# Edge-network phase `edges`: hidden layer built already turned in PSUM, with the pipeline and its semaphores shortened

A Trainium2 kernel in raw Bass, reviewed for correctness before it was run.

## The reference

~~~python
import numpy as np
import jax
import jax.numpy as jnp
def _softmax(x, axis=-1):
    return jax.nn.softmax(x, axis=axis)
def _gelu(x):
    return jax.nn.gelu(x, approximate=True)
def _silu(x):
    return jax.nn.silu(x)
def _sigmoid(x):
    return jax.nn.sigmoid(x)
def _layernorm(x, axis=-1, eps=1e-05):
    m = jnp.mean(x, axis=axis, keepdims=True)
    v = jnp.var(x, axis=axis, keepdims=True)
    return (x - m) / jnp.sqrt(v + eps)
def _scatter_add(tgt, idx, src, axis=0):
    return tgt.at[idx].add(src)
def _segment_sum(src, seg, n):
    return jax.ops.segment_sum(src, seg, n)
kernel_name = 'mk_gnn_resnorm_d2_gnn_r8_6a9ec3'
def setup_inputs(seed: int=0):
    np.random.seed(seed)
    _w = jnp.asarray
    def _rec_inputs():
        import jax
        import jax.numpy as jnp
        _gk = jax.random.key(seed)
        x = -0.000202 + 1 * jax.random.normal(jax.random.fold_in(_gk, 1), (6250, 128), jnp.float32)
        src = jax.random.randint(jax.random.fold_in(_gk, 2), (100000,), 0, 6250, jnp.int32)
        dst = jnp.minimum((6250 * jax.random.uniform(jax.random.fold_in(_gk, 3), (100000,)) ** 2.0).astype(jnp.int32), 49999)
        _o = jnp.argsort(dst, stable=True)
        src = src[_o]
        dst = dst[_o]
        edge_attr_2 = 0.000279007 + 1.00013 * jax.random.normal(jax.random.fold_in(_gk, 11), (100000, 2), jnp.float32)
        edge_attr_8 = 0.000398945 + 1.00003 * jax.random.normal(jax.random.fold_in(_gk, 12), (100000, 8), jnp.float32)
        return (x, src, dst, edge_attr_2, edge_attr_8)
    x, src, dst, edge_attr_2, edge_attr_8 = _rec_inputs()
    def _L0_gnn_setup():
        import jax, jax.numpy as jnp
        import numpy as np
        N = 6250
        E = 100000
        F = 128
        H = 8
        D = F // H
        key = jax.random.key(seed)
        ks = jax.random.split(key, 12)
        s = 0.02
        return {'node_features': jax.random.normal(ks[0], (N, F), dtype=jnp.float32), 'edge_index': jax.random.randint(ks[1], (2, E), 0, N, dtype=jnp.int32), 'attention_mask': jax.random.normal(ks[2], (E, H), dtype=jnp.float32), 'Wq': jax.random.normal(ks[3], (F, F), dtype=jnp.float32) * s, 'bq': jnp.zeros((F,), dtype=jnp.float32), 'Wk': jax.random.normal(ks[4], (F, F), dtype=jnp.float32) * s, 'bk': jnp.zeros((F,), dtype=jnp.float32), 'Wv': jax.random.normal(ks[5], (F, F), dtype=jnp.float32) * s, 'bv': jnp.zeros((F,), dtype=jnp.float32), 'Wo': jax.random.normal(ks[6], (F, F), dtype=jnp.float32) * s, 'bo': jnp.zeros((F,), dtype=jnp.float32)}
    _L0_gnn_all = _L0_gnn_setup()
    _L0_gnn_in = {k: v for k, v in _L0_gnn_all.items() if k in ('Wq', 'bq', 'Wk', 'bk', 'Wv', 'bv', 'Wo', 'bo')}
    del _L0_gnn_all
    def _L1_gnn_setup():
        import jax, jax.numpy as jnp
        import numpy as np
        N_NODES = 6250
        N_EDGES = 75000
        IN_NF = 128
        OUT_NF = 128
        HID = 128
        IN_EF = 2
        def _linear_params(key, fan_in, fan_out):
            kw, kb = jax.random.split(key)
            bound = 1.0 / np.sqrt(fan_in)
            W = jax.random.uniform(kw, (fan_in, fan_out), minval=-bound, maxval=bound, dtype=jnp.float32)
            b = jax.random.uniform(kb, (fan_out,), minval=-bound, maxval=bound, dtype=jnp.float32)
            return (W, b)
        key = jax.random.key(seed)
        ks = jax.random.split(key, 8)
        x = jax.random.normal(ks[0], (N_NODES, IN_NF), dtype=jnp.float32)
        edge_features = jax.random.normal(ks[1], (N_EDGES, IN_EF), dtype=jnp.float32)
        edge_idx = jax.random.randint(ks[2], (2, N_EDGES), 0, N_NODES, dtype=jnp.int64 if jax.config.jax_enable_x64 else jnp.int32)
        eW1, eb1 = _linear_params(ks[3], IN_NF * 2 + IN_EF, HID)
        eW2, eb2 = _linear_params(ks[4], HID, HID)
        nW1, nb1 = _linear_params(ks[5], HID + IN_NF, HID)
        nW2, nb2 = _linear_params(ks[6], HID, OUT_NF)
        return {'x': x, 'edge_features': edge_features, 'edge_idx': edge_idx, 'eW1': eW1, 'eb1': eb1, 'eW2': eW2, 'eb2': eb2, 'nW1': nW1, 'nb1': nb1, 'nW2': nW2, 'nb2': nb2}
    _L1_gnn_all = _L1_gnn_setup()
    _L1_gnn_in = {k: v for k, v in _L1_gnn_all.items() if k in ('eW1', 'eb1', 'eW2', 'eb2', 'nW1', 'nb1', 'nW2', 'nb2')}
    del _L1_gnn_all
    return {'x': x, 'src': src, 'dst': dst, 'edge_attr_2': edge_attr_2, 'edge_attr_8': edge_attr_8, 'L0_gnn_Wq': _L0_gnn_in['Wq'], 'L0_gnn_bq': _L0_gnn_in['bq'], 'L0_gnn_Wk': _L0_gnn_in['Wk'], 'L0_gnn_bk': _L0_gnn_in['bk'], 'L0_gnn_Wv': _L0_gnn_in['Wv'], 'L0_gnn_bv': _L0_gnn_in['bv'], 'L0_gnn_Wo': _L0_gnn_in['Wo'], 'L0_gnn_bo': _L0_gnn_in['bo'], 'L1_gnn_eW1': _L1_gnn_in['eW1'], 'L1_gnn_eb1': _L1_gnn_in['eb1'], 'L1_gnn_eW2': _L1_gnn_in['eW2'], 'L1_gnn_eb2': _L1_gnn_in['eb2'], 'L1_gnn_nW1': _L1_gnn_in['nW1'], 'L1_gnn_nb1': _L1_gnn_in['nb1'], 'L1_gnn_nW2': _L1_gnn_in['nW2'], 'L1_gnn_nb2': _L1_gnn_in['nb2']}
def reference(x, src, dst, edge_attr_2, edge_attr_8, L0_gnn_Wq, L0_gnn_bq, L0_gnn_Wk, L0_gnn_bk, L0_gnn_Wv, L0_gnn_bv, L0_gnn_Wo, L0_gnn_bo, L1_gnn_eW1, L1_gnn_eb1, L1_gnn_eW2, L1_gnn_eb2, L1_gnn_nW1, L1_gnn_nb1, L1_gnn_nW2, L1_gnn_nb2):
    import jax
    import jax.numpy as jnp
    def _L0_gnn_ref(node_features, edge_index, attention_mask, Wq, bq, Wk, bk, Wv, bv, Wo, bo):
        import jax, jax.numpy as jnp
        import numpy as np
        N = 6250
        E = 100000
        F = 128
        H = 8
        D = F // H
        src, dest = (edge_index[0], edge_index[1])
        q = (node_features @ Wq.T + bq).reshape(N, H, D)
        k = (node_features @ Wk.T + bk).reshape(N, H, D)
        v = (node_features @ Wv.T + bv).reshape(N, H, D)
        scores = jnp.sum(q[src] * k[dest], axis=-1) / jnp.sqrt(jnp.float32(D))
        scores = scores + attention_mask
        seg_max = jax.ops.segment_max(scores, src, num_segments=N)
        ex = jnp.exp(scores - seg_max[src])
        seg_sum = jax.ops.segment_sum(ex, src, num_segments=N)
        weights = ex / seg_sum[src]
        weighted = v[src] * weights[:, :, None]
        out = jax.ops.segment_sum(weighted, dest, num_segments=N)
        out = out.reshape(N, F)
        return out @ Wo.T + bo
    def _L1_gnn_ref(x, edge_features, edge_idx, eW1, eb1, eW2, eb2, nW1, nb1, nW2, nb2):
        import jax, jax.numpy as jnp
        import numpy as np
        N_NODES = 6250
        N_EDGES = 75000
        IN_NF = 128
        OUT_NF = 128
        HID = 128
        IN_EF = 2
        def _linear_params(key, fan_in, fan_out):
            kw, kb = jax.random.split(key)
            bound = 1.0 / np.sqrt(fan_in)
            W = jax.random.uniform(kw, (fan_in, fan_out), minval=-bound, maxval=bound, dtype=jnp.float32)
            b = jax.random.uniform(kb, (fan_out,), minval=-bound, maxval=bound, dtype=jnp.float32)
            return (W, b)
        row, col = (edge_idx[0], edge_idx[1])
        edge_in = jnp.concatenate([x[row], x[col], edge_features], axis=-1)
        h = jax.nn.silu(edge_in @ eW1 + eb1)
        edge_feat = jax.nn.silu(h @ eW2 + eb2)
        agg = jax.ops.segment_sum(edge_feat, row, num_segments=x.shape[0])
        node_in = jnp.concatenate([x, agg], axis=-1)
        out = jax.nn.silu(node_in @ nW1 + nb1) @ nW2 + nb2
        return out
    edge_index = jnp.stack([src, dst])
    x = _layernorm(x + _L0_gnn_ref(x, edge_index, edge_attr_8, L0_gnn_Wq, L0_gnn_bq, L0_gnn_Wk, L0_gnn_bk, L0_gnn_Wv, L0_gnn_bv, L0_gnn_Wo, L0_gnn_bo), axis=-1)
    x = _layernorm(x + _L1_gnn_ref(x, edge_attr_2, edge_index, L1_gnn_eW1, L1_gnn_eb1, L1_gnn_eW2, L1_gnn_eb2, L1_gnn_nW1, L1_gnn_nb1, L1_gnn_nW2, L1_gnn_nb2), axis=-1)
    return x
_drawn_inputs = setup_inputs
def setup_inputs(seed=0):
    import zlib
    import numpy as np
    out = dict(_drawn_inputs(seed))
    spreads = {'L0_gnn_bq': (0.0, 0.8),
     'L0_gnn_bk': (0.0, 0.8),
     'L0_gnn_bv': (0.0, 0.1),
     'L0_gnn_bo': (0.0, 0.1)}
    factors = {'edge_attr_2': 8.0,
     'edge_attr_8': 3.83,
     'L0_gnn_Wq': 8.0,
     'L0_gnn_Wk': 8.0,
     'L0_gnn_Wv': 3.018,
     'L1_gnn_eb1': 4.234,
     'L1_gnn_nb1': 4.889}
    for name, (base, spread) in spreads.items():
        noise = np.random.default_rng([zlib.crc32(name.encode()), seed]).standard_normal(out[name].shape)
        drawn = base * np.exp(spread * noise) if base else spread * noise
        out[name] = jnp.asarray(drawn.astype(out[name].dtype))
    for name, factor in factors.items():
        out[name] = (out[name] * factor).astype(out[name].dtype)
    return out
~~~

## The kernel before

This version passed the check below.

Parts that the change does not touch are left out, as marked.

~~~python
from contextlib import ExitStack
import concourse.bass as bass
from concourse import mybir
ALU = mybir.AluOpType
ACT = mybir.ActivationFunctionType
AX_X = mybir.AxisListType.X
F32 = mybir.dt.float32
BF16 = mybir.dt.bfloat16
I32 = mybir.dt.int32
P = 128
N = 6250
E = 100000
F = 128
H = 8
D = F // H
NW = -(-N // P)
NP = NW * P
LAST = N - (NW - 1) * P
ET = 784
LASTE = E - (P - 1) * ET
G = 4
NT = -(-(E // P + NW) // (2 * G)) * 2 * G
SLOTS = NT * P
PAIRS = NT // (2 * G)
R = 16
C_ATTR, C_DST, C_SL, C_ID = 8, 10, 11, 12
WC = NW + 1
NOSLOT = float(1 << 27)
CHUNKS = P // H
CT = NT // CHUNKS
LINE = CT * P
ACC = 4
AROWS = NP + P
ZC = 10
BIG = float(2 ** 100)
EPS = 1e-5
MARK = 1.1
PG = 8
IT = ET // PG
RF = NT // 16
class Ctx:
    pass
def semaphores(nc, stack, names):
    return [stack.enter_context(nc.semaphore(n)) for n in names.split()]
# ... lines 45 to 55 left out
def constants(c):
    nc, k = c.nc, c.stack
    sb = lambda n, s, d: k.enter_context(nc.sbuf_tensor(n, s, d))
# ... lines 59 to 70 left out
    with ExitStack() as t:
        ii = t.enter_context(nc.sbuf_tensor("iota_int", [P, P], I32))
        li = t.enter_context(nc.sbuf_tensor("lane_int", [P, 1], I32))
        lf = t.enter_context(nc.sbuf_tensor("lane_float", [P, 1], F32))
# ... lines 75 to 113 left out
SIDES = ("src", "dst")
# ... lines 115 to 186 left out
def count_nodes(c, e):
# ... lines 188 to 192 left out
    with ExitStack() as t:
        sb = lambda n, s, d: t.enter_context(nc.sbuf_tensor(n, s, d))
# ... lines 195 to 209 left out
        ps_c = t.enter_context(nc.psum_tensor("ps_count", [P, 512], F32))
        ps_n = t.enter_context(nc.psum_tensor("ps_nodes", [P, 512], F32))
        ps_e = t.enter_context(nc.psum_tensor("ps_ends", [P, 512], F32))
        ps_w = [t.enter_context(nc.psum_tensor(f"ps_win{n}", [P, 512], F32)) for n in range(2)]
        HT = NT // 2
# ... lines 215 to 292 left out
def place_and_project(c, e, a):
# ... lines 294 to 302 left out
    with ExitStack() as t:
        sb = lambda n, s, d: t.enter_context(nc.sbuf_tensor(n, s, d))
# ... lines 305 to 328 left out
        pst = t.enter_context(nc.psum_tensor("ps_place_t", [P, PG * P], BF16))
        psg = t.enter_context(nc.psum_tensor("ps_gram", [P, PG * P], F32))
        pss = [t.enter_context(nc.psum_tensor(f"ps_slots{b}", [P, 512], F32)) for b in range(2)]
        pstab = t.enter_context(nc.psum_tensor("ps_table", [P, 512], F32))
        psx = t.enter_context(nc.psum_tensor("ps_qkv", [P, 512], F32))
# ... lines 334 to 550 left out
NG = NT // G
RING = 4
# ... lines 553 to 583 left out
def score(c):
# ... lines 585 to 591 left out
    SG = 2 * G
    GH = SG * H
    NS = NT // SG
    with ExitStack() as t:
        sb = lambda n, s, d: t.enter_context(nc.sbuf_tensor(n, s, d))
# ... lines 597 to 604 left out
        psq = [t.enter_context(nc.psum_tensor(f"ps_q{b}", [P, 1024], F32)) for b in range(2)]
        pst = t.enter_context(nc.psum_tensor("ps_oht", [P, 1024], BF16))
        psl = t.enter_context(nc.psum_tensor("ps_line", [P, 512], F32))
        psi = t.enter_context(nc.psum_tensor("ps_ids", [P, 512], F32))
# ... lines 609 to 721 left out
def softmax(c):
# ... lines 723 to 726 left out
    QUARTERS = 4
    QL = LINE // QUARTERS
    with ExitStack() as t:
        sb = lambda n, s, d: t.enter_context(nc.sbuf_tensor(n, s, d))
# ... lines 731 to 744 left out
        ps_sh = t.enter_context(nc.psum_tensor("ps_shift", [P, 512], F32))
        ps_h = t.enter_context(nc.psum_tensor("ps_heads", [P, 512], F32))
        ps_c = t.enter_context(nc.psum_tensor("ps_carry", [P, 512], F32))
        s, pen = c.sc, c.pen
        CARRIES = 4
# ... lines 750 to 846 left out
def weigh(c):
    nc = c.nc
    names = ("we_onehot we_turned we_onehot_t we_v we_dst we_away we_row we_same we_contrib we_merged we_first "
             "we_pick we_index we_out")
    (s_oh, s_tr, s_oht, s_v, s_dst, s_away, s_row, s_same, s_con, s_mrg, s_first, s_pick, s_idx, s_out) = semaphores(
        nc, c.sems, names)
    s_sent = semaphores(nc, c.stack, "we_sent0 we_sent1 we_sent2 we_sent3")
    s_turn, s_added, s_pad = semaphores(nc, c.sems, "we_scatter_turn we_sum_free we_padded")
    s_inv, s_weight, s_first_turned, s_kept = semaphores(
        nc, c.sems, "we_inverse we_weight we_first_turned we_weight_kept")
    CP = 256
    GH = G * H
    total = c.tab[:, :, :].rearrange("p j n -> p (j n)")[:, 0:2 * LINE].bitcast(F32)
    with ExitStack() as t:
        sb = lambda n, s, d: t.enter_context(nc.sbuf_tensor(n, s, d))
# ... lines 862 to 872 left out
        pst = t.enter_context(nc.psum_tensor("ps_we_oht", [P, 1024], BF16))
        psw = pst[:, G * P:G * P + 2 * P].bitcast(F32)
        psv = [t.enter_context(nc.psum_tensor(f"ps_v{b}", [P, 512], F32)) for b in range(2)]
        psd = t.enter_context(nc.psum_tensor("ps_dst_row", [P, 512], F32))
        psm = [t.enter_context(nc.psum_tensor(f"ps_merged{b}", [P, G * CP], F32)) for b in range(2)]
        merged = [psm[b][:, :].rearrange("p (k c) -> p k c", c=CP) for b in range(2)]
        with nc.Block() as block:
            @block.gpsimd
            def _(pool):
                def scatter(g, r):
                    pool.wait_ge(s_out, g + 1)
                    pool.wait_ge(s_idx, g + 1)
                    pool.sem_inc(s_turn, 1)
                    for k in range(G):
# ... lines 887 to 894 left out
            def _(dve):
                dve.tensor_copy(con[:, :, :, F], c.mark[:, 0:1].unsqueeze(2).to_broadcast([P, 2, G])).then_inc(s_pad, 1)
                def inverse(g, r):
                    if r == 0:
                        cols = bass.ds(g * GH, P)
                        dve.reciprocal(total[:, cols], total[:, cols]).then_inc(s_inv, RING)
                def divide(g, r):
                    if r == 0:
# ... lines 903 to 905 left out
                        dve.tensor_tensor(share[:, :], c.sc[:, cols], total[:, cols], ALU.mult).then_inc(s_weight, RING)
                def front(g, r):
                    wait_count(dve, s_tr, g - 1)
                    rec = c.rec[:, bass.ds(g * G, G), :]
                    lane_onehot(dve, c, g * G, G, oh[:, r % 2]).then_inc(s_oh, 1)
                    wait_count(dve, s_same, g - RING + 1)
                    dve.tensor_copy(dst[:, r, :], rec[:, :, C_DST]).then_inc(s_dst, 1)
# ... lines 913 to 935 left out
                def choose(g, r):
                    b = r % 2
                    dve.wait_ge(s_first, g + 1)
                    dve.tensor_tensor(pick[:, b, :], first[:, b, :], away[:, r, :], ALU.mult).then_inc(s_pick, 1)
                def index(g, r):
                    b = r % 2
                    dve.wait_ge(s_pick, g + 1)
                    for k in range(G):
                        wait_count(dve, s_sent[k], 16 * (g - RING + 1))
                    dve.tensor_scalar(idx[:, r, :], pick[:, b, :], c.trash[:, 0:1], None, ALU.add).then_inc(s_idx, 1)
                def step(g, r):
                    for by, work in ((-2, test), (-1, alike), (-2, choose), (2, front), (-2, index), (-1, weighed),
# ... lines 948 to 955 left out
            def _(act):
                def weights(g):
                    act.activation(c.sc[:, bass.ds(g * GH, P)], psw, ACT.Copy).then_inc(s_kept, RING)
                def turned(g, r):
                    act.wait_ge(s_tr, g + 1)
                    if r == RING - 1 and group_at(g, r, 1)[2]:
                        weights(g + 1)
                    wait_count(act, s_v, g - 1)
                    act.activation(oht[:, r % 2].rearrange("p k n -> p (k n)"), pst[:, 0:G * P],
                                   ACT.Copy).then_inc(s_oht, 1)
                def leave(g, r):
                    act.wait_ge(s_mrg, g + 1)
                    for k in range(G):
                        wait_count(act, s_sent[k], 16 * (g - RING + 1))
                    wait_count(act, s_first, g - RING + 1)
                    act.activation(rows[:, r], merged[r % 2][:, :, 0:F + 1], ACT.Copy).then_inc(s_out, 1)
                def step(g, r):
                    for by, work in ((0, turned), (-2, leave)):
# ... lines 974 to 980 left out
            def _(pe):
                pe.wait_ge(s_pad, 1)
                def turn_weights(g):
                    pe.wait_ge(s_weight, g + RING)
                    return pe.transpose(psw, share[:, :], c.ident[:, :])
                turn_weights(0).then_inc(s_first_turned, 1)
                pe.wait_ge(s_kept, RING)
                def turn(g, r):
                    b = r % 2
                    pe.wait_ge(s_oh, g + 1)
                    wait_count(pe, s_oht, g)
                    if r == RING - 1 and group_at(g, r, 1)[2]:
                        turn_weights(g + 1)
                    for k in range(G):
                        ins = pe.transpose(pst[:, k * P:(k + 1) * P], oh[:, b, :, k], c.identb[:, :])
                    ins.then_inc(s_tr, 1)
                def rows_of(g, r):
                    pe.wait_ge(s_dst, g + 1)
# ... lines 999 to 1003 left out
                def values(g, r):
                    b = r % 2
                    win = load_windows(pe, c, c.pe_regs, "src", g)
                    pe.wait_ge(s_oht, g + 1)
                    wait_count(pe, s_con, g - 1)
                    for k in range(G):
# ... lines 1010 to 1028 left out
def collect(c):
    nc = c.nc
    s_add, s_tr, s_out = semaphores(nc, c.sems, "co_added co_turned co_sums")
    s_in = semaphores(nc, c.sems, "co_in0 co_in1")
    with ExitStack() as t:
        sb = lambda n, s, d: t.enter_context(nc.sbuf_tensor(n, s, d))
# ... lines 1035 to 1037 left out
        ps = [t.enter_context(nc.psum_tensor(f"ps_co{b}", [P, 512], F32)) for b in range(2)]
        with nc.Block() as block:
# ... lines 1040 to 1048 left out
            def _(dve):
                def add(g, b):
                    m = batch_size(g) * F
                    rows = lambda n: cin[:, b, n].rearrange("p w f -> p (w f)")[:, 0:m]
                    dve.wait_ge(s_in[b], ACC * batch_count(g, b))
                    wait_count(dve, s_tr, g - 1)
                    for n in range(2):
                        dve.tensor_tensor(part[:, b, n, 0:m], rows(2 * n), rows(2 * n + 1), ALU.add).then_inc(s_add, 1)
# ... lines 1057 to 1060 left out
            def _(pe):
                def turn(g, b):
                    pe.wait_ge(s_add, 3 * g + 3)
                    wait_count(pe, s_out, g - 1)
                    for k in range(batch_size(g)):
                        ins = pe.transpose(ps[b][:, k * P:(k + 1) * P], tot[:, b, k * F:(k + 1) * F], c.ident[:, :])
                    ins.then_inc(s_tr, 1)
                each_batch(pe, turn)
            @block.scalar
            def _(act):
                def leave(g, b):
                    m = batch_size(g) * P
                    act.wait_ge(s_tr, g + 1)
                    act.activation(c.vals[:, bass.ds(g * BW * P, m)], ps[b][:, 0:m], ACT.Copy).then_inc(s_out, 1)
                each_batch(act, leave)
BW = 4
BATCHES = NW // BW + 1
CH = 7
def each_batch(eng, step, lead=0, lag=0):
    for g in range(-lead, 2):
        step(g, g % 2)
# ... lines 1082 to 1099 left out
def add_projected(c, a):
    nc = c.nc
    s_w, s_set, s_turn, s_acc, s_o, s_res = semaphores(nc, c.sems, "ap_in ap_set ap_turn ap_acc ap_o ap_res")
    s_x = semaphores(nc, c.sems, "ap_x_in0 ap_x_in1")
    with ExitStack() as t:
        sb = lambda n, s, d: t.enter_context(nc.sbuf_tensor(n, s, d))
# ... lines 1106 to 1110 left out
        pso = [t.enter_context(nc.psum_tensor(f"ps_o{b}", [P, 512], F32)) for b in range(2)]
        with nc.Block() as block:
# ... lines 1113 to 1117 left out
            def _(sp):
                sp.dma_start(wo[:, :], a["WoT"]).then_inc(s_w, 16)
                sp.dma_start(bo[:, :], a["bo"].rearrange("(o n) -> o n", o=1)).then_inc(s_w, 16)
                sp.wait_ge(s_set, 2)
                def load(g, b, m):
# ... lines 1123 to 1129 left out
            def _(act):
                def sums_in(g, b):
                    n = batch_size(g) * P
                    wait_count(act, s_o, g - 1)
                    act.sem_inc(s_turn, 1)
                    act.activation(accs[:, b, 0:n], c.vals[:, bass.ds(g * BW * P, n)], ACT.Copy).then_inc(s_acc, 1)
                each_batch(act, sums_in)
            @block.tensor
            def _(pe):
                pe.wait_ge(s_w, 32)
                pe.wait_ge(s_set, 1)
                def project(g, b):
# ... lines 1142 to 1145 left out
                    for k in range(m):
                        ins = pe.matmul(pso[b][:, k * F:(k + 1) * F], accs[:, b, k * P:(k + 1) * P], wo[:, :],
                                        start=False, stop=(k == m - 1))
                    ins.then_inc(s_o, 1)
                each_batch(pe, project)
            @block.vector
            def _(dve):
                def add(g, b):
                    m = batch_size(g)
                    dve.wait_ge(s_x[b], batch_count(g, b))
                    dve.wait_ge(s_o, g + 1)
                    dve.tensor_tensor(c.work[:, bass.ds(g * BW * F, m * F)], pso[b][:, 0:m * F],
                                      xr[:, b, 0:m, :].rearrange("p w f -> p (w f)"), ALU.add).then_inc(s_res, 1)
# ... lines 1159 to 1162 left out
def normalise_table(c, name, rows, last):
    nc = c.nc
    (s_eps, s_sum, s_mean, s_cen, s_sq, s_var, s_std, s_rstd, s_norm, s_out) = semaphores(
        nc, c.sems, " ".join(f"{name}_{n}" for n in "eps sum mean centred square var std rstd normed out".split()))
    with ExitStack() as t:
        sb = lambda n, s, d: t.enter_context(nc.sbuf_tensor(name + n, s, d))
# ... lines 1169 to 1176 left out
        with nc.Block() as block:
# ... lines 1178 to 1181 left out
            def _(dve):
                def subtotal(j, ws):
                    dve.tensor_reduce(total[:, ws], table[:, ws, :], AX_X, ALU.add).then_inc(s_sum, 1)
                def means(j, ws):
                    dve.wait_ge(s_sum, j + 1)
                    dve.tensor_scalar(mean[:, ws], total[:, ws], 1.0 / F, None, ALU.mult).then_inc(s_mean, 1)
                def centre(j, ws):
# ... lines 1189 to 1235 left out
def edge_inputs(c, a):
    nc = c.nc
    s_w, s_set, s_turn, s_dturn, s_xs, s_tr, s_x1t, s_x1tab, s_ab, s_a, s_b = semaphores(
        nc, c.sems, "ei_in ei_set ei_turn ei_dve_turn ei_rows ei_turned ei_x1t ei_x1_table ei_ab ei_a ei_b")
    s_bo = semaphores(nc, c.sems, "ei_b_out0 ei_b_out1")
    with ExitStack() as t:
        sb = lambda n, s, d: t.enter_context(nc.sbuf_tensor(n, s, d))
# ... lines 1243 to 1248 left out
        psx = [t.enter_context(nc.psum_tensor(f"ps_x{b}", [P, 512], F32)) for b in range(2)]
        psa = [t.enter_context(nc.psum_tensor(f"ps_a{b}", [P, 512], F32)) for b in range(2)]
        psb = [t.enter_context(nc.psum_tensor(f"ps_b{b}", [P, 512], F32)) for b in range(2)]
        with nc.Block() as block:
# ... lines 1253 to 1256 left out
            def _(sp):
                sp.dma_start(w1[:, 0:F], a["eW1"][0:F, :]).then_inc(s_w, 16)
                sp.dma_start(w1[:, F:2 * F], a["eW1"][F:2 * F, :]).then_inc(s_w, 16)
                sp.dma_start(b1[:, :], a["eb1"].rearrange("(o n) -> o n", o=1)).then_inc(s_w, 16)
                def store(g, b):
                    sp.wait_ge(s_b, g + 1)
                    sp.dma_start(batch_rows(c.b_dram, g), bt[:, b, 0:batch_size(g), :]).then_inc(s_bo[b], 16)
                each_batch(sp, store)
# ... lines 1265 to 1267 left out
            def _(act):
                def rows_in(g, b, m):
                    wait_count(act, s_tr, g - 1)
                    act.sem_inc(s_turn, 1)
                    act.activation(xs[:, b, 0:m * F], c.work[:, bass.ds(g * BW * F, m * F)], ACT.Copy).then_inc(s_xs, 1)
                def turned(g, b, m):
                    act.wait_ge(s_tr, g + 1)
                    wait_count(act, s_ab, g - 1)
                    wait_count(act, s_x1tab, g - 1)
                    act.activation(x1t[:, b, 0:m * P], psx[b][:, 0:m * P], ACT.Copy).then_inc(s_x1t, 1)
                def destination_half(g, b, m):
                    act.wait_ge(s_ab, g + 1)
                    wait_count(act, s_bo[b], batch_count(g, b) - 16)
                    act.activation(bt[:, b, 0:m, :].rearrange("p w f -> p (w f)"), psb[b][:, 0:m * F],
                                   ACT.Copy).then_inc(s_b, 1)
                each_batch(act, lambda g, b: at_batches(g, b, ((1, rows_in), (0, turned), (-1, destination_half))),
                           lead=1, lag=1)
            @block.tensor
            def _(pe):
                pe.wait_ge(s_w, 48)
                pe.wait_ge(s_set, 1)
                def turn(g, b, m):
                    pe.wait_ge(s_xs, g + 1)
                    wait_count(pe, s_x1t, g - 1)
                    for k in range(m):
                        ins = pe.transpose(psx[b][:, k * P:(k + 1) * P], xs[:, b, k * F:(k + 1) * F], c.ident[:, :])
                    ins.then_inc(s_tr, 1)
                def halves(g, b, m):
                    pe.wait_ge(s_x1t, g + 1)
                    wait_count(pe, s_a, g - 1)
                    wait_count(pe, s_b, g - 1)
                    bias_rows(pe, psa[b], one, b1, m)
                    for k in range(m):
# ... lines 1301 to 1316 left out
def attribute_parts(c, a, parts, weights):
    nc = c.nc
    s_w, s_part, s_rest, s_wp, s_sel, s_z = semaphores(nc, c.sems, "ap_w ap_part ap_rest ap_wp ap_sel ap_zeroed")
    K = 9 * 2 * G
    with ExitStack() as t:
        sb = lambda n, s, d: t.enter_context(nc.sbuf_tensor(n, s, d))
# ... lines 1323 to 1327 left out
        with nc.Block() as block:
            @block.gpsimd
            def _(pool):
                pool.memset(wr[:, :], 0.0).then_inc(s_z, 1)
            @block.sync
            def _(sp):
                sp.wait_ge(s_z, 1)
                for n in range(K // 2):
                    sp.dma_start(wr[2 * n:2 * n + 2, :], a["eW1"][2 * F:2 * F + 2, :]).then_inc(s_w, 16)
            @block.vector
            def _(dve):
# ... lines 1339 to 1343 left out
                for i in range(3):
                    dve.tensor_copy(view(i), flat).then_inc(s_part, 1)
                    dve.wait_ge(s_part, i + 1)
                    if i < 2:
                        dve.tensor_tensor(flat, flat, view(i), ALU.subtract).then_inc(s_rest, 1)
                        dve.wait_ge(s_rest, i + 2)
                dve.wait_ge(s_w, 16 * (K // 2))
                for i in range(3):
                    dve.tensor_copy(wp[:, i, :], wr[:, :]).then_inc(s_wp, 1)
# ... lines 1353 to 1363 left out
                    dve.tensor_scalar(weights[:, k, :], wp[:, 0, :], sel[:, 0, k:k + 1], None, ALU.mult).then_inc(s_sel, 1)
                    n += 1
                    for i in (1, 2):
                        dve.wait_ge(s_sel, n)
                        dve.scalar_tensor_tensor(out=weights[:, k, :], in0=wp[:, i, :], scalar=sel[:, i, k:k + 1],
                                                 in1=weights[:, k, :], op0=ALU.mult, op1=ALU.add).then_inc(s_sel, 1)
                        n += 1
def edges(c, a):
    nc = c.nc
    names = ("ed_weights ed_padded ed_onehot ed_onehot_f ed_turned ed_onehot_t ed_index ed_attr ed_z ed_sum_z ed_h "
             "ed_h_turned ed_h_t ed_o ed_f ed_sums ed_added ed_bias")
    (s_w, s_pad, s_oh, s_ohf, s_tr, s_oht, s_idx, s_at, s_z, s_zs, s_h, s_htr, s_ht, s_o, s_f, s_sum,
     s_add, s_bias) = semaphores(nc, c.sems, names)
    s_b = semaphores(nc, c.stack, "ed_b_in0 ed_b_in1 ed_b_in2 ed_b_in3")
    (s_turn,) = semaphores(nc, c.sems, "ed_gather_turn")
    K = 9 * 2 * G
    GP = G * P
    with ExitStack() as t:
        sb = lambda n, s, d: t.enter_context(nc.sbuf_tensor(n, s, d))
        parts = c.work[:, 0:NT * 3].bitcast(BF16)
        wc = sb("w_attr", [P, G, F], BF16)
        attribute_parts(c, a, parts, wc)
        w2 = sb("w_2", [P, F], F32)
        b2 = sb("b_2", [P, F], F32)
        b2p = sb("b_2_parts", [P, 3, F], BF16)
        b2k = sb("b_2_rows", [P, F], BF16)
        oh = sb("ed_oh", [P, RING, P, G], BF16)
        ohf = sb("ed_ohf", [P, 2, P, G], F32)
        oht = sb("ed_oht", [P, 2, G + 1, P], BF16)
        idx = sb("ed_idx", [P, RING, G], I32)
        bg = sb("ed_bg", [P, RING, G * F], F32)
        attr = sb("ed_attrs", [P, RING, P], BF16)
        h = sb("ed_hs", [P, 2, G * F], F32)
        ht = sb("ed_hts", [P, 2, GP], F32)
        ef = sb("ed_efs", [P, 2, G, F], F32)
        pst = t.enter_context(nc.psum_tensor("ps_ed_oht", [P, 1024], BF16))
        psz = [t.enter_context(nc.psum_tensor(f"ps_z{b}", [P, 512], F32)) for b in range(2)]
        psh = t.enter_context(nc.psum_tensor("ps_ed_ht", [P, 512], F32))
        pso = [t.enter_context(nc.psum_tensor(f"ps_ed_o{b}", [P, 512], F32)) for b in range(2)]
        pss = [t.enter_context(nc.psum_tensor(f"ps_ed_s{b}", [P, 512], F32)) for b in range(2)]
        with nc.Block() as block:
            @block.sync
            def _(sp):
                sp.dma_start(w2[:, :], a["eW2"]).then_inc(s_w, 16)
                sp.dma_start(b2[:, :], row_vector(a["eb2"], F)).then_inc(s_w, 16)
            @block.gpsimd
            def _(pool):
                pool.memset(attr[:, :, :], 0.0).then_inc(s_pad, 1)
                def gather(g, r):
                    pool.wait_ge(s_idx, g + 1)
                    wait_count(pool, s_zs, g - RING + 1)
                    pool.sem_inc(s_turn, 1)
                    for k in range(G):
                        pool.indirect_dma_start(bg[:, r, k * F:(k + 1) * F], None, c.b_dram[:, :],
                                                bass.IndirectOffsetOnAxis(ap=idx[:, r, k:k + 1], axis=0)
                                                ).then_inc(s_b[r], 16)
                each_group(pool, gather)
            @block.vector
            def _(dve):
                def index(g, r):
                    dve.tensor_copy(idx[:, r, :], c.rec[:, bass.ds(g * G, G), C_DST]).then_inc(s_idx, 1)
                def front(g, r):
                    wait_count(dve, s_tr, g - RING + 1)
                    wait_count(dve, s_ohf, g - RING + 1)
                    lane_onehot(dve, c, g * G, G, oh[:, r]).then_inc(s_oh, 1)
                    dve.tensor_copy(attr[:, r, 0:K].rearrange("p (j x) -> p j x", j=3),
                                    parts[:, bass.ds(g * 6 * G, 6 * G)].unsqueeze(1).to_broadcast([P, 3, 6 * G])
                                    ).then_inc(s_at, 1)
                def summed(g, r):
                    b = r % 2
                    dve.wait_ge(s_z, g + 1)
                    dve.wait_ge(s_b[r], ring_count(g, r, 16 * G))
                    wait_count(dve, s_htr, g - 1)
                    dve.tensor_tensor(h[:, b, :], psz[b][:, :], bg[:, r, :], ALU.add).then_inc(s_zs, 1)
                def widen(g, r):
                    dve.wait_ge(s_oh, g + 1)
                    wait_count(dve, s_sum, g - 1)
                    dve.tensor_copy(ohf[:, r % 2].rearrange("p n k -> p (n k)"),
                                    oh[:, r].rearrange("p n k -> p (n k)")).then_inc(s_ohf, 1)
                def back(g, r):
                    win = load_windows(dve, c, c.dve_regs, "src", g)
                    dve.wait_ge(s_sum, g + 1)
                    for k in range(G):
                        dve.wait_ge(s_add, G * g + k + 1)
                        acc = c.vals[:, bass.ds(win[k] * P, P)]
                        dve.tensor_tensor(acc, acc, pss[r % 2][:, k * P:(k + 1) * P], ALU.add).then_inc(s_add, 1)
                def step(g, r):
                    for by, work in ((-1, summed), (3, index), (-2, widen), (2, front), (-4, back)):
                        at, slot, there = group_at(g, r, by)
                        if there:
                            work(at, slot)
                dve.memset(c.vals[:, :], 0.0).then_inc(s_add, 1)
                dve.wait_ge(s_pad, 1)
                dve.wait_ge(s_w, 32)
                n = 0
                for j in range(3):
                    dve.tensor_copy(b2p[:, j, :], b2[:, :]).then_inc(s_bias, 1)
                    n += 1
                    dve.wait_ge(s_bias, n)
                    if j < 2:
                        dve.tensor_tensor(b2[:, :], b2[:, :], b2p[:, j, :], ALU.subtract).then_inc(s_bias, 1)
                        n += 1
                        dve.wait_ge(s_bias, n)
                dve.tensor_scalar(b2k[:, :], b2p[:, 0, :], c.ident[:, 0:1], None, ALU.mult).then_inc(s_bias, 1)
                for j in (1, 2):
                    n += 1
                    dve.wait_ge(s_bias, n)
                    dve.scalar_tensor_tensor(out=b2k[:, :], in0=b2p[:, j, :], scalar=c.ident[:, j:j + 1],
                                             in1=b2k[:, :], op0=ALU.mult, op1=ALU.add).then_inc(s_bias, 1)
                each_group(dve, step, lead=3, lag=4, rings=2)
            @block.scalar
            def _(act):
                def turned(g, r):
                    act.wait_ge(s_tr, g + 1)
                    wait_count(act, s_z, g - 1)
                    act.activation(oht[:, r % 2].rearrange("p k n -> p (k n)"), pst[:, 0:GP + P],
                                   ACT.Copy).then_inc(s_oht, 1)
                def hidden(g, r):
                    act.wait_ge(s_zs, g + 1)
                    act.activation(h[:, r % 2, :], h[:, r % 2, :], ACT.Silu).then_inc(s_h, 1)
                def columns(g, r):
                    act.wait_ge(s_htr, g + 1)
                    wait_count(act, s_o, g - 1)
                    act.activation(ht[:, r % 2, :], psh[:, :], ACT.Copy).then_inc(s_ht, 1)
                def feature(g, r):
                    act.wait_ge(s_o, g + 1)
                    wait_count(act, s_sum, g - 1)
                    act.activation(ef[:, r % 2].rearrange("p k f -> p (k f)"), pso[r % 2][:, :],
                                   ACT.Silu).then_inc(s_f, 1)
                def step(g, r):
                    for by, work in ((-1, hidden), (1, turned), (-1, columns), (-2, feature)):
                        at, slot, there = group_at(g, r, by)
                        if there:
                            work(at, slot)
                each_group(act, step, lead=1, lag=2, rings=2)
            @block.tensor
            def _(pe):
                pe.wait_ge(s_w, 32)
                pe.wait_ge(s_bias, 8)
                def turn(g, r):
                    pe.wait_ge(s_oh, g + 1)
                    pe.wait_ge(s_at, g + 1)
                    wait_count(pe, s_oht, g)
                    for k in range(G):
                        pe.transpose(pst[:, k * P:(k + 1) * P], oh[:, r, :, k], c.identb[:, :])
                    pe.transpose(pst[:, GP:GP + P], attr[:, r, :], c.identb[:, :]).then_inc(s_tr, 1)
                def inputs(g, r):
                    b = r % 2
                    win = load_windows(pe, c, c.pe_regs, "src", g)
                    pe.wait_ge(s_oht, g + 1)
                    wait_count(pe, s_zs, g - 1)
                    for k in range(G):
                        z = psz[b][:, k * F:(k + 1) * F]
                        pe.matmul(z, oht[:, b, G, :], wc[:, k, :], start=True, stop=False)
                        for j in range(3):
                            ins = pe.matmul(z, oht[:, b, k, :], c.tab[:, j, bass.ds(win[k] * F, F)],
                                            start=False, stop=(j == 2))
                    ins.then_inc(s_z, 1)
                def turn_hidden(g, r):
                    pe.wait_ge(s_h, g + 1)
                    wait_count(pe, s_ht, g)
                    for k in range(G):
                        ins = pe.transpose(psh[:, k * P:(k + 1) * P], h[:, r % 2, k * F:(k + 1) * F], c.ident[:, :])
                    ins.then_inc(s_htr, 1)
                def second(g, r):
                    b = r % 2
                    pe.wait_ge(s_ht, g + 1)
                    wait_count(pe, s_f, g - 1)
                    pe.matmul(pso[b][:, :].rearrange("p (k f) -> p k f", k=G), c.ones[:, :],
                              b2k[:, :].unsqueeze(1).to_broadcast([P, G, F]), start=True, stop=False)
                    for k in range(G):
                        ins = pe.matmul(pso[b][:, k * F:(k + 1) * F], ht[:, b, k * P:(k + 1) * P], w2[:, :],
                                        start=False, stop=(k == G - 1))
                    ins.then_inc(s_o, 1)
                def sums(g, r):
                    b = r % 2
                    pe.wait_ge(s_f, g + 1)
                    pe.wait_ge(s_ohf, g + 1)
                    wait_count(pe, s_add, G * (g - 1) + 1)
                    for k in range(G):
                        ins = pe.matmul(pss[b][:, k * P:(k + 1) * P], ef[:, b, k, :], ohf[:, b, :, k],
                                        start=True, stop=True)
                    ins.then_inc(s_sum, 1)
                def step(g, r):
                    for by, work in ((1, turn), (0, inputs), (-3, sums), (-1, turn_hidden), (-2, second)):
                        at, slot, there = group_at(g, r, by)
                        if there:
                            work(at, slot)
                each_group(pe, step, lead=1, lag=3, rings=2)
def node_mlp(c, a):
    nc = c.nc
    s_w, s_set, s_pre, s_hid, s_o, s_res = semaphores(nc, c.sems, "nm_in nm_set nm_pre nm_hid nm_o nm_res")
    s_x = semaphores(nc, c.sems, "nm_x1_in0 nm_x1_in1")
    with ExitStack() as t:
        sb = lambda n, s, d: t.enter_context(nc.sbuf_tensor(n, s, d))
        wx = sb("w_nx", [P, F], F32)
        wa = sb("w_na", [P, F], F32)
        w2 = sb("w_n2", [P, F], F32)
# ... lines 1562 to 1566 left out
        psh = [t.enter_context(nc.psum_tensor(f"ps_h{b}", [P, 512], F32)) for b in range(2)]
        pso = [t.enter_context(nc.psum_tensor(f"ps_nm_o{b}", [P, 512], F32)) for b in range(2)]
        with nc.Block() as block:
# ... lines 1570 to 1573 left out
            def _(sp):
                sp.dma_start(wx[:, :], a["nW1"][0:F, :]).then_inc(s_w, 16)
                sp.dma_start(wa[:, :], a["nW1"][F:2 * F, :]).then_inc(s_w, 16)
                sp.dma_start(w2[:, :], a["nW2"]).then_inc(s_w, 16)
                sp.dma_start(b1[:, :], a["nb1"].rearrange("(n o) -> n o", o=1)).then_inc(s_w, 16)
                sp.dma_start(b2[:, :], a["nb2"].rearrange("(o n) -> o n", o=1)).then_inc(s_w, 16)
                def load(g, b):
                    wait_count(sp, s_res, g - 1)
# ... lines 1582 to 1584 left out
            def _(pe):
                pe.wait_ge(s_w, 80)
                pe.wait_ge(s_set, 1)
                def first(g, b, m):
                    wait_count(pe, s_hid, g - 1)
                    cols = bass.ds(g * BW * P, m * P)
                    pe.matmul(psh[b][:, 0:m * P], wx[:, :], c.x1t[:, cols], start=True, stop=False)
                    pe.matmul(psh[b][:, 0:m * P], wa[:, :], c.vals[:, cols], start=False, stop=True).then_inc(s_pre, 1)
                def second(g, b, m):
                    pe.wait_ge(s_hid, g + 1)
                    wait_count(pe, s_res, g - 1)
                    bias_rows(pe, pso[b], one, b2, m)
                    for k in range(m):
                        ins = pe.matmul(pso[b][:, k * F:(k + 1) * F], hid[:, b, k * P:(k + 1) * P], w2[:, :],
                                        start=False, stop=(k == m - 1))
                    ins.then_inc(s_o, 1)
                each_batch(pe, lambda g, b: at_batches(g, b, ((1, first), (0, second))), lead=1)
            @block.scalar
            def _(act):
                act.wait_ge(s_w, 80)
                def hidden(g, b):
                    n = batch_size(g) * P
                    act.wait_ge(s_pre, g + 1)
                    wait_count(act, s_o, g - 1)
                    act.activation(hid[:, b, 0:n], psh[b][:, 0:n], ACT.Silu, bias=b1[:, 0:1]).then_inc(s_hid, 1)
                each_batch(act, hidden)
            @block.vector
            def _(dve):
                def add(g, b):
                    m = batch_size(g)
                    dve.wait_ge(s_x[b], batch_count(g, b))
                    dve.wait_ge(s_o, g + 1)
                    dve.tensor_tensor(c.work[:, bass.ds(g * BW * F, m * F)], pso[b][:, 0:m * F],
                                      xr[:, b, 0:m, :].rearrange("p w f -> p (w f)"), ALU.add).then_inc(s_res, 1)
# ... lines 1619 to 1626 left out
def program(nc, a, out):
    with ExitStack() as stack:
        c = Ctx()
        c.nc, c.stack = nc, stack
        dram = lambda n, s: nc.dram_tensor(n, s, F32, kind="Internal").ap()
# ... lines 1632 to 1639 left out
        sb = lambda st, n, s, d: st.enter_context(nc.sbuf_tensor(n, s, d))
# ... lines 1641 to 1686 left out
def kernel(**inputs):
# ... lines 1688 to 1696 left out
    for name, v in given.items():
        v = np.ascontiguousarray(v)
        arrays[f"in_{name}_dram"] = v
        a[name] = nc.dram_tensor(f"in_{name}_dram", v.shape, mybir.dt.from_np(v.dtype), kind="ExternalInput").ap()
    out = nc.dram_tensor("out_dram", (N, F), F32, kind="ExternalOutput").ap()
# ... lines 1702 to 1705 left out
~~~

## The change

The edge MLP used to form its first layer edge-major, add the gathered destination rows on the Vector engine, apply SiLU, then transpose and copy the result before the second matmul. The new version swaps the matmul operands so that PSUM holds the hidden layer feature-major, and adds the gathered rows with a transposing matmul into the same accumulation. SiLU then goes straight from PSUM to `ht`. The add, the hidden transposes, one copy, one PSUM bank and one SBUF buffer go away, and the later stages move one group earlier.

~~~diff
--- before.py
+++ after.py
@@ -1369,11 +1369,11 @@
                                                  in1=weights[:, k, :], op0=ALU.mult, op1=ALU.add).then_inc(s_sel, 1)
                         n += 1
 def edges(c, a):
     nc = c.nc
-    names = ("ed_weights ed_padded ed_onehot ed_onehot_f ed_turned ed_onehot_t ed_index ed_attr ed_z ed_sum_z ed_h "
-             "ed_h_turned ed_h_t ed_o ed_f ed_sums ed_added ed_bias")
-    (s_w, s_pad, s_oh, s_ohf, s_tr, s_oht, s_idx, s_at, s_z, s_zs, s_h, s_htr, s_ht, s_o, s_f, s_sum,
+    names = ("ed_weights ed_padded ed_onehot ed_onehot_f ed_turned ed_onehot_t ed_index ed_attr ed_z ed_h "
+             "ed_o ed_f ed_sums ed_added ed_bias")
+    (s_w, s_pad, s_oh, s_ohf, s_tr, s_oht, s_idx, s_at, s_z, s_h, s_o, s_f, s_sum,
      s_add, s_bias) = semaphores(nc, c.sems, names)
     s_b = semaphores(nc, c.stack, "ed_b_in0 ed_b_in1 ed_b_in2 ed_b_in3")
     (s_turn,) = semaphores(nc, c.sems, "ed_gather_turn")
     K = 9 * 2 * G
@@ -1392,14 +1392,12 @@
         oht = sb("ed_oht", [P, 2, G + 1, P], BF16)
         idx = sb("ed_idx", [P, RING, G], I32)
         bg = sb("ed_bg", [P, RING, G * F], F32)
         attr = sb("ed_attrs", [P, RING, P], BF16)
-        h = sb("ed_hs", [P, 2, G * F], F32)
         ht = sb("ed_hts", [P, 2, GP], F32)
         ef = sb("ed_efs", [P, 2, G, F], F32)
         pst = t.enter_context(nc.psum_tensor("ps_ed_oht", [P, 1024], BF16))
         psz = [t.enter_context(nc.psum_tensor(f"ps_z{b}", [P, 512], F32)) for b in range(2)]
-        psh = t.enter_context(nc.psum_tensor("ps_ed_ht", [P, 512], F32))
         pso = [t.enter_context(nc.psum_tensor(f"ps_ed_o{b}", [P, 512], F32)) for b in range(2)]
         pss = [t.enter_context(nc.psum_tensor(f"ps_ed_s{b}", [P, 512], F32)) for b in range(2)]
         with nc.Block() as block:
             @block.sync
@@ -1410,9 +1408,9 @@
             def _(pool):
                 pool.memset(attr[:, :, :], 0.0).then_inc(s_pad, 1)
                 def gather(g, r):
                     pool.wait_ge(s_idx, g + 1)
-                    wait_count(pool, s_zs, g - RING + 1)
+                    wait_count(pool, s_z, g - RING + 1)
                     pool.sem_inc(s_turn, 1)
                     for k in range(G):
                         pool.indirect_dma_start(bg[:, r, k * F:(k + 1) * F], None, c.b_dram[:, :],
                                                 bass.IndirectOffsetOnAxis(ap=idx[:, r, k:k + 1], axis=0)
@@ -1428,14 +1426,8 @@
                     lane_onehot(dve, c, g * G, G, oh[:, r]).then_inc(s_oh, 1)
                     dve.tensor_copy(attr[:, r, 0:K].rearrange("p (j x) -> p j x", j=3),
                                     parts[:, bass.ds(g * 6 * G, 6 * G)].unsqueeze(1).to_broadcast([P, 3, 6 * G])
                                     ).then_inc(s_at, 1)
-                def summed(g, r):
-                    b = r % 2
-                    dve.wait_ge(s_z, g + 1)
-                    dve.wait_ge(s_b[r], ring_count(g, r, 16 * G))
-                    wait_count(dve, s_htr, g - 1)
-                    dve.tensor_tensor(h[:, b, :], psz[b][:, :], bg[:, r, :], ALU.add).then_inc(s_zs, 1)
                 def widen(g, r):
                     dve.wait_ge(s_oh, g + 1)
                     wait_count(dve, s_sum, g - 1)
                     dve.tensor_copy(ohf[:, r % 2].rearrange("p n k -> p (n k)"),
@@ -1447,9 +1439,9 @@
                         dve.wait_ge(s_add, G * g + k + 1)
                         acc = c.vals[:, bass.ds(win[k] * P, P)]
                         dve.tensor_tensor(acc, acc, pss[r % 2][:, k * P:(k + 1) * P], ALU.add).then_inc(s_add, 1)
                 def step(g, r):
-                    for by, work in ((-1, summed), (3, index), (-2, widen), (2, front), (-4, back)):
+                    for by, work in ((3, index), (-1, widen), (2, front), (-3, back)):
                         at, slot, there = group_at(g, r, by)
                         if there:
                             work(at, slot)
                 dve.memset(c.vals[:, :], 0.0).then_inc(s_add, 1)
@@ -1469,34 +1461,31 @@
                     n += 1
                     dve.wait_ge(s_bias, n)
                     dve.scalar_tensor_tensor(out=b2k[:, :], in0=b2p[:, j, :], scalar=c.ident[:, j:j + 1],
                                              in1=b2k[:, :], op0=ALU.mult, op1=ALU.add).then_inc(s_bias, 1)
-                each_group(dve, step, lead=3, lag=4, rings=2)
+                each_group(dve, step, lead=3, lag=3, rings=2)
             @block.scalar
             def _(act):
                 def turned(g, r):
                     act.wait_ge(s_tr, g + 1)
                     wait_count(act, s_z, g - 1)
                     act.activation(oht[:, r % 2].rearrange("p k n -> p (k n)"), pst[:, 0:GP + P],
                                    ACT.Copy).then_inc(s_oht, 1)
                 def hidden(g, r):
-                    act.wait_ge(s_zs, g + 1)
-                    act.activation(h[:, r % 2, :], h[:, r % 2, :], ACT.Silu).then_inc(s_h, 1)
-                def columns(g, r):
-                    act.wait_ge(s_htr, g + 1)
+                    act.wait_ge(s_z, g + 1)
                     wait_count(act, s_o, g - 1)
-                    act.activation(ht[:, r % 2, :], psh[:, :], ACT.Copy).then_inc(s_ht, 1)
+                    act.activation(ht[:, r % 2, :], psz[r % 2][:, :], ACT.Silu).then_inc(s_h, 1)
                 def feature(g, r):
                     act.wait_ge(s_o, g + 1)
                     wait_count(act, s_sum, g - 1)
                     act.activation(ef[:, r % 2].rearrange("p k f -> p (k f)"), pso[r % 2][:, :],
                                    ACT.Silu).then_inc(s_f, 1)
                 def step(g, r):
-                    for by, work in ((-1, hidden), (1, turned), (-1, columns), (-2, feature)):
+                    for by, work in ((1, turned), (0, hidden), (-1, feature)):
                         at, slot, there = group_at(g, r, by)
                         if there:
                             work(at, slot)
-                each_group(act, step, lead=1, lag=2, rings=2)
+                each_group(act, step, lead=1, lag=1, rings=2)
             @block.tensor
             def _(pe):
                 pe.wait_ge(s_w, 32)
                 pe.wait_ge(s_bias, 8)
@@ -1510,25 +1499,22 @@
                 def inputs(g, r):
                     b = r % 2
                     win = load_windows(pe, c, c.pe_regs, "src", g)
                     pe.wait_ge(s_oht, g + 1)
-                    wait_count(pe, s_zs, g - 1)
+                    wait_count(pe, s_h, g - 1)
                     for k in range(G):
-                        z = psz[b][:, k * F:(k + 1) * F]
-                        pe.matmul(z, oht[:, b, G, :], wc[:, k, :], start=True, stop=False)
+                        z = psz[b][:, k * P:(k + 1) * P]
+                        pe.matmul(z, wc[:, k, :], oht[:, b, G, :], start=True, stop=False)
                         for j in range(3):
-                            ins = pe.matmul(z, oht[:, b, k, :], c.tab[:, j, bass.ds(win[k] * F, F)],
-                                            start=False, stop=(j == 2))
+                            pe.matmul(z, c.tab[:, j, bass.ds(win[k] * F, F)], oht[:, b, k, :], start=False, stop=False)
+                        if k == 0:
+                            pe.wait_ge(s_b[r], ring_count(g, r, 16 * G))
+                        ins = pe.matmul(z, bg[:, r, k * F:(k + 1) * F], c.ident[:, :], start=False, stop=True,
+                                        is_transpose=True)
                     ins.then_inc(s_z, 1)
-                def turn_hidden(g, r):
-                    pe.wait_ge(s_h, g + 1)
-                    wait_count(pe, s_ht, g)
-                    for k in range(G):
-                        ins = pe.transpose(psh[:, k * P:(k + 1) * P], h[:, r % 2, k * F:(k + 1) * F], c.ident[:, :])
-                    ins.then_inc(s_htr, 1)
                 def second(g, r):
                     b = r % 2
-                    pe.wait_ge(s_ht, g + 1)
+                    pe.wait_ge(s_h, g + 1)
                     wait_count(pe, s_f, g - 1)
                     pe.matmul(pso[b][:, :].rearrange("p (k f) -> p k f", k=G), c.ones[:, :],
                               b2k[:, :].unsqueeze(1).to_broadcast([P, G, F]), start=True, stop=False)
                     for k in range(G):
@@ -1544,13 +1530,13 @@
                         ins = pe.matmul(pss[b][:, k * P:(k + 1) * P], ef[:, b, k, :], ohf[:, b, :, k],
                                         start=True, stop=True)
                     ins.then_inc(s_sum, 1)
                 def step(g, r):
-                    for by, work in ((1, turn), (0, inputs), (-3, sums), (-1, turn_hidden), (-2, second)):
+                    for by, work in ((1, turn), (0, inputs), (-2, sums), (-1, second)):
                         at, slot, there = group_at(g, r, by)
                         if there:
                             work(at, slot)
-                each_group(pe, step, lead=1, lag=3, rings=2)
+                each_group(pe, step, lead=1, lag=2, rings=2)
 def node_mlp(c, a):
     nc = c.nc
     s_w, s_set, s_pre, s_hid, s_o, s_res = semaphores(nc, c.sems, "nm_in nm_set nm_pre nm_hid nm_o nm_res")
     s_x = semaphores(nc, c.sems, "nm_x1_in0 nm_x1_in1")
~~~

## The check

The check is the build for the chip, then a run in the instruction-level simulator with its race detector on. The run must end, and the outputs must be finite and agree with the reference within bounds. The ways it can end:

A. it passes
B. a data race: two accesses to the same memory (SBUF, PSUM or DRAM) that nothing orders, a PSUM bank conflict among them
C. a semaphore race: a wait that different increments can meet, or an increment or clear that is not ordered with a wait and can change what the wait sees
D. deadlock or hang: instructions wait on each other for ever, whether the build finds the cycle, the simulator stops, or the run times out
E. NaN or inf turns up in an output or on the way
F. wrong values: finite, but they differ from the reference by more than the check allows
G. a read of memory that was never written or still holds another tile's data, or an access out of bounds
H. the build refuses the kernel: no space, an operand or instruction that the hardware rules do not allow, or a check of the builder such as low-precision accumulation
I. the chip stops the program with an error

## The review, before the run

Sizes: NT = 832 and NG = 208 with G = 4 and RING = 4. Below, "step g" means one call of an engine's `step`.

**`idx` (least trusted).** DVE writes it in `index`: `dve.tensor_copy(idx[:, r, :], ...)`, which has no wait of its own. The Pool's indirect gathers read it. Group g+3 uses the slot of group g-1, and step g runs `index(g+3)`.

- Before, the order `((-1, summed), (3, index), ...)` protected the slot. `summed(g-1)` waited on `s_b[r]` for gather g-1, and only then did `index(g+3)` overwrite that gather's offsets.
- Now `summed` is gone and `index` comes first in `((3, index), (-1, widen), (2, front), (-3, back))`.
- What DVE knows when step g starts comes from step g-1. `widen(g-2)` and `back(g-4)` both give `s_sum >= g-3`, so `sums(g-4)` is done.
- PE runs `sums(g-4)` in its step g-2, after `inputs(g-2)`, which waited for gather g-2. `front(g+1)` gives only `s_tr >= g-2`, which is weaker.
- The proof therefore reaches gather g-2, one group short of the g-1 that is needed.
- `s_turn` is incremented by the Pool, but nothing in `edges` waits on it. `s_idx` runs from DVE to Pool only.

The start is barer still. At step 1, `index(4)` rewrites slot 0. After `dve.wait_ge(s_pad, 1)`, for the Pool's memset, DVE has by then passed no wait that depends on the Pool or on any group's PE work: `back` has not begun, and the `front` counts are at or below zero. Gather 0 is not ordered before that write.

The Trainium skill's DMA page makes the full completion count the ordering a kernel has on a transfer. That count now goes to PE alone. If the Pool is the slow engine, the overwrite can also land in time, and gather g-1 would fetch the rows of group g+3.

**`bg`.** The gather refills a slot after `wait_count(pool, s_z, g - RING + 1)`, so `inputs(g-4)` is done. The last transposing matmul carries `s_z`. PE waits for all four DMAs with `ring_count(g, r, 16 * G)`. Safe.

**`psz`.** `inputs(g)` waits `s_h >= g-1`, so `hidden(g-2)` has read that bank. `hidden(g)` waits `s_z >= g+1`. Safe.

**`ht`.** `hidden(g)` waits `s_o >= g-1`, and `second(g)` waits `s_h >= g+1`. Safe.

**`oht`, `pst`, `oh`, `attr`.** `turned` waits on `s_z`, `turn` on `s_oht`, and `front` on both `s_tr` and `s_ohf`. Safe.

**`ef`, `ohf`, `pso`, `pss`.** `feature` and `widen` wait `s_sum >= g-1`, and `second` waits `s_f >= g-1`. `sums` waits `s_add >= 4(g-1)+1`, which with the memset's one increment means `back(g-2)` is done. Safe.

**Deadlock.** PE step g needs ACT and DVE work from step g-1 at latest. ACT step g needs PE step g, and DVE step g needs PE step g-1. Gather g needs `index(g)` from DVE step g-3 and `inputs(g-4)`. There is no cycle. The leads and lags (DVE 3/3, ACT 1/1, PE 1/2) cover the offsets.

**Banks and space.** `pst` 1, `psz` 2, `pso` 2 and `pss` 2 make seven banks. SBUF use falls.

**Layout.** `wc[:, k, :]` and the table window are now stationary and `oht` moves, so z is [feature, edge]. `bg` against `c.ident` gives its transpose in the same shape. `second` reads `ht` as its stationary operand, as before.

**Numerics and legality.** The transposing matmul has `start=False` in an open fp32 group. The skill's PSUM page says 1- and 2-byte transposes never accumulate, but this one is fp32 with fp32 output, so that rule does not cover it. Whether the model adds or overwrites is a smaller doubt, as is the register-held stationary window.

**Semaphores.** `s_z` and `s_h` are each raised once per group by one engine. `s_b[r]` is shared only by one group's four DMAs, because the next user of the slot waits for `s_z`. No ambiguous wait was found.

The unordered rewrite of `idx` is the fault. A detector that follows semaphores should report DVE's write against the gather's offset read.

Chances: A 5, B 79, C 2, D 1, E 1, F 6, G 1, H 4, I 1.

Forecast: B.

## The result

The version failed with a data race.

~~~text
RaceCondition: Single-core race (core 0)
WRITE(ed_idx) without proper synchronization with prior op WRITE(ed_idx) which is DVE instruction #4538, but this WRITE is only synchronized with DVE instructions through #4536.
Prior Instruction I-10102 : DVE TensorCopy out=[dt.int32@ed_idx_set:[[16, 128], [1, 4]]] in=[dt.float32@records_set+10:[[13312, 128], [16, 4]]]  update:S[ed_index]++1
Current Instruction I-10112 : DVE TensorCopy out=[dt.int32@ed_idx_set:[[16, 128], [1, 4]]] in=[dt.float32@records_set+266:[[13312, 128], [16, 4]]]  update:S[ed_index]++1
~~~

## The repair

A later version passed the same check. Against the failing version:

~~~diff
--- before.py
+++ after.py
@@ -1413,18 +1413,19 @@
                     pool.sem_inc(s_turn, 1)
                     for k in range(G):
                         pool.indirect_dma_start(bg[:, r, k * F:(k + 1) * F], None, c.b_dram[:, :],
                                                 bass.IndirectOffsetOnAxis(ap=idx[:, r, k:k + 1], axis=0)
                                                 ).then_inc(s_b[r], 16)
                 each_group(pool, gather)
             @block.vector
             def _(dve):
                 def index(g, r):
+                    wait_count(dve, s_b[r], (g - r) * (16 * G // RING))
                     dve.tensor_copy(idx[:, r, :], c.rec[:, bass.ds(g * G, G), C_DST]).then_inc(s_idx, 1)
                 def front(g, r):
                     wait_count(dve, s_tr, g - RING + 1)
                     wait_count(dve, s_ohf, g - RING + 1)
                     lane_onehot(dve, c, g * G, G, oh[:, r]).then_inc(s_oh, 1)
                     dve.tensor_copy(attr[:, r, 0:K].rearrange("p (j x) -> p j x", j=3),
                                     parts[:, bass.ds(g * 6 * G, 6 * G)].unsqueeze(1).to_broadcast([P, 3, 6 * G])
                                     ).then_inc(s_at, 1)
                 def widen(g, r):
~~~

## Why

**The fault.** In the failing version `index` writes a ring slot of `idx` with no wait:

`dve.tensor_copy(idx[:, r, :], c.rec[:, bass.ds(g * G, G), C_DST]).then_inc(s_idx, 1)`

Before the change, `summed` stood first in DVE's step list. Its line `dve.wait_ge(s_b[r], ring_count(g, r, 16 * G))` made DVE wait for gather g-1 just before `index(g+3)` refilled that slot. The gather itself starts only after `pool.wait_ge(s_idx, g + 1)`. That one wait therefore told DVE two things: the gather had finished with the slot, and DVE's own earlier write to it had completed. The change moved the add to PE, and the wait moved with it to `inputs`. The slot's writer kept nothing.

**The message.** A record is 16 floats wide and a group has G = 4 of them, so groups lie 64 floats apart. `records_set+10` is group 0, since C_DST = 10. `records_set+266` is 256 floats further, which is group 4. The pair is `index(0)` and `index(4)`, both on slot 0.

With `lead=3` and `(3, index)`, `index(0)` runs at step -3 and `index(4)` at step 1. `index` is first in each step, so only `index(0)` to `index(3)` and `front(0)` to `front(2)` stand before `index(4)`. The waits of those fronts ask for counts of zero or less. The first `widen` and the first `back` come later.

DVE's last real wait on its own work is thus in the bias block. There `n` reaches 7, which covers the first `scalar_tensor_tensor` but not the second. If instructions are numbered one by one without waits, those two are #4536 and #4537, and `index(0)` is #4538. That matches "only synchronized with DVE instructions through #4536".

**Two holes.** The reported write-against-write pair belongs to the start. From step 2 on, `widen(g-2)` at step g-1 has waited `dve.wait_ge(s_oh, g + 1)` for the one-hot of `front(g-2)`. That one-hot follows `index(g-1)` in DVE's order, so the older write to the slot is covered, if DVE completes in order as the word "through" suggests.

The overwrite against the gather's offset read is open on every reuse. DVE's waits on `s_sum` reach only gather g-2, while `index(g+3)` overwrites the offsets of gather g-1.

**The repair.** It is one line:

`wait_count(dve, s_b[r], (g - r) * (16 * G // RING))`

16 * G // RING is 16. For g = 4 and r = 0 the count is 64, which is four transfers of 16 from gather 0. For g = 8 it is 128. In general it is 64 for each earlier group in the slot, so every earlier gather has landed. Because the gather waited on `s_idx`, the older DVE write is ordered too.

This is a cure. It closes both holes for every trip, and the version with it passed. Waiting only on `s_idx` would answer the reported pair and leave the gather's read open (not run). The repair touches nothing else: the operand swap, the transposing matmul with `start=False`, the dropped semaphores and the new leads and lags all stayed in the version that passed.

**Not settled.** The output does not show why the detector named the write pair rather than the gather's read. Gather 0 may not yet have read the slot, or writes may be compared first. No run shows which offsets a gather would actually have used.

## On a chip

The reported pair by itself should do little harm, because the Trainium skill's "PSUM — Partial Sum Buffer" page calls the VectorE queue strict FIFO, so the two writes start in program order, with other DVE instructions between them. The hole beside it can do harm: no line holds DVE back until gather g-1 has read its offsets, so a slow Pool could fetch group g+3's rows and give finite wrong sums. That second point rests on the code; no run shows it happening.

## The review in hindsight

The review was right in letter, buffer and trip. The deciding step was to ask what still ordered `idx` after `summed` was removed: "`summed` is gone and `index` comes first". It then counted DVE's remaining waits and found them one group short. Its start-up case, "At step 1, `index(4)` rewrites slot 0", is the trip that the tool's record offsets give.

One flaw is real. It expected the detector to report "DVE's write against the gather's offset read", and the report was DVE's write against DVE's own earlier write. At that trip the review looked for a wait "that depends on the Pool or on any group's PE work" and did not ask whether DVE had waited for its own `index(0)`.

The code shows that it had not. The last wait before the loop is `dve.wait_ge(s_bias, n)` with n = 7, and the first `widen`, which waits on `s_oh`, runs only after `index(4)` in step 1. The same missing wait opens both pairs, so the forecast did not depend on this.

## What to carry to other kernels

When a stage is removed or moved to another engine, list every wait it held and ask which later instructions of the old engine relied on it. A wait for input data may also be the only guard on refilling an offset or index ring. Check the first reuse of each ring slot separately, because the steady-state waits may not have begun. Count a DVE write after an earlier DVE write to the same memory as needing a wait or an explicit drain as well: the detector here did not accept program order for it.
